# A change to a kernel

A Trainium2 kernel in raw Bass. Each change is traced through the code before it is run; then its result is given, and at the end why.

## The inputs

From the reference program:

~~~python
kernel_name = 'mk_perceiver_d1_seqx_r2_d1a2cd'
~~~

The reference program's inputs, by name, type and shape:

~~~text
x: float32 [8, 128, 512]
ctx_1024: float32 [8, 2048, 512]
L0_xattn_Wq: float32 [512, 512]
L0_xattn_Wk: float32 [512, 512]
L0_xattn_Wv: float32 [512, 512]
L0_xattn_Wo: float32 [512, 512]
L0_attn_key: float32 [1024, 2, 512]
L0_attn_value: float32 [1024, 2, 512]
L0_attn_in_w: float32 [1536, 512]
L0_attn_in_b: float32 [1536]
L0_attn_out_w: float32 [512, 512]
L0_attn_out_b: float32 [512]
L0_ffn_router_w: float32 [8, 512]
L0_ffn_w1: float32 [8, 512, 2048]
L0_ffn_w2: float32 [8, 2048, 512]
~~~

## The kernel

This version passes the check below. Parts that the changes do not touch are left out, as marked.

~~~python
import concourse.bass as bass
from concourse import mybir
from contextlib import ExitStack
from math import sqrt
f32 = mybir.dt.float32
f16 = mybir.dt.float16
bf16 = mybir.dt.bfloat16
i32 = mybir.dt.int32
u32 = mybir.dt.uint32
ALU = mybir.AluOpType
ACT = mybir.ActivationFunctionType
AX = mybir.AxisListType
P = 128
B, T, D = 8, 128, 512
S = 2048
H, HD = 16, 32
EC = D // P
# ... lines 18 to 22 left out
WSCALE = 1024.0
# ... lines 24 to 31 left out
class Steps:
    def __init__(self, eng, sem, base=0):
        self.eng, self.sem, self.base, self.n = eng, sem, base, 0
    def did(self, instruction):
        instruction.then_inc(self.sem, 1)
        self.n += 1
# ... lines 38 to 43 left out
    for sem, value in waits:
        eng.wait_ge(sem, value)
def cross_attention(nc, x, ctxT, wqT, wkT, wvT, woT, wiT, qoT, weights_q, wmax, wscale, x1, x1_stats, ident, ident16, ones, ones16):
    SLOTS = 4
    with ExitStack() as c:
        def sb(name, shape, dt):
            return c.enter_context(nc.sbuf_tensor(name, shape, dt))
        def sem(name):
            return c.enter_context(nc.semaphore(name))
# ... lines 53 to 66 left out
        xt_hi = sb("xt_hi", [P, EC, T], f16)
        xt_lo = sb("xt_lo", [P, EC, T], f16)
# ... lines 69 to 89 left out
        po = c.enter_context(nc.psum_tensor("po", [P, 512], f32))
# ... lines 91 to 103 left out
        xt_ready = sem("xt_ready")
# ... lines 105 to 126 left out
        ot_ready = sem("ot_ready")
        o_ready = sem("o_ready")
# ... lines 129 to 176 left out
        with nc.Block() as block:
            @block.sync
            def _(sp):
# ... lines 180 to 194 left out
                def stack_k(b, g):
# ... lines 196 to 199 left out
                    for row, part in ((0, k_hi), (HD, k_lo), (2 * HD, k_hi)):
                        for j in range(GH):
                            sp.dma_start(ks[row:row + HD, j, :], part[HD * j:HD * j + HD, :]).then_inc(ks_in, 16)
# ... lines 203 to 301 left out
            def _(act):
                def split_w(i):
                    act.wait_ge(w_in[i], 16)
                    act.activation(w_hi[:, W_ORDER[i]], w_stage[i], ACT.Copy, scale=WSCALE).then_inc(w_hi_ready, 1)
                def split_ctx(b, s):
# ... lines 307 to 309 left out
                    act.activation(ctx_hi[:, s // 2, 2 * (s % 2):2 * (s % 2) + 2, :], stage[:, s % SLOTS], ACT.Copy).then_inc(stage_hi, 1)
                def copy_v(b, half, n):
# ... lines 312 to 318 left out
                    act.activation(v_sb[:, half, 2 * n:2 * n + 2, :],
                                   proj[where % 2][:, :].rearrange("p (c d) -> p c d", c=2),
                                   ACT.Copy, scale=1.0 / WSCALE).then_inc(proj_act, 1)
                def split_k(b, g, kb):
# ... lines 323 to 326 left out
                    act.activation(k_hi[:, 512 * kb:512 * kb + 512], proj[where % 2][:, :], ACT.Copy,
                                   scale=1.0 / WSCALE).then_inc(proj_act, 1)
# ... lines 329 to 334 left out
                def set_row(b, g):
                    act.wait_ge(row_ready, 4 * b + g + 1)
                    act.activation(qs[QK:QKM, 4 * g:4 * g + 4, :],
                                   misc[QK:QKM, :].rearrange("p (j t) -> p j t", j=GH), ACT.Copy).then_inc(row_set, 1)
# ... lines 339 to 353 left out
                def split_xt(b):
                    act.wait_ge(xt_ready, b + 1)
                    act.activation(xt_hi[:, :, :], misc[:, :].rearrange("p (c t) -> p c t", c=EC), ACT.Copy).then_inc(xt_split_hi, 1)
                def split_q(b):
# ... lines 358 to 362 left out
                    act.activation(q_hi[:, :, :], misc[:, :].rearrange("p (g t) -> p g t", g=G), ACT.Copy,
                                   scale=1.0 / WSCALE).then_inc(q_split_hi, 1)
# ... lines 365 to 431 left out
            def _(dve):
                steps = Steps(dve, v_step)
                def split_w(i):
                    dve.wait_ge(w_hi_ready, i + 1)
                    dve.scalar_tensor_tensor(w_lo[:, W_ORDER[i]], w_stage[i], WSCALE, w_hi[:, W_ORDER[i]],
                                             ALU.mult, ALU.subtract).then_inc(w_lo_ready, 1)
                def split_ctx(b, s):
                    dve.wait_ge(stage_hi, 8 * b + s + 1)
                    at = (slice(None), s // 2, slice(2 * (s % 2), 2 * (s % 2) + 2))
                    dve.tensor_tensor(ctx_lo[at], stage[:, s % SLOTS], ctx_hi[at], ALU.subtract).then_inc(stage_lo, 1)
                def split_k(b, g, kb):
# ... lines 443 to 445 left out
                    dve.scalar_tensor_tensor(k_lo[part], proj[where % 2][:, :], 1.0 / WSCALE,
                                             k_hi[part], ALU.mult, ALU.subtract).then_inc(k_low, 1)
# ... lines 448 to 456 left out
                def normalise(b):
                    if not (isinstance(b, int) and b == 0):
                        dve.wait_ge(xt_ready, b)
                    dve.tensor_scalar(xn[:, :], x1[:, bass.ds(b, 1), :].rearrange("p a d -> p (a d)"),
                                      mv[:, bass.ds(b, 1), 0], rs[:, bass.ds(b, 1)],
                                      ALU.subtract, ALU.mult).then_inc(xn_ready, 1)
                def split_xt(b):
                    dve.wait_ge(xt_split_hi, b + 1)
                    dve.tensor_tensor(xt_lo[:, :, :], misc[:, :].rearrange("p (c t) -> p c t", c=EC), xt_hi[:, :, :],
                                      ALU.subtract).then_inc(xt_split_lo, 1)
                def split_q(b):
                    dve.wait_ge(q_split_hi, b + 1)
                    dve.scalar_tensor_tensor(q_lo[:, :, :], misc[:, :].rearrange("p (g t) -> p g t", g=G), 1.0 / WSCALE,
                                             q_hi[:, :, :], ALU.mult, ALU.subtract).then_inc(q_split_lo, 1)
# ... lines 471 to 493 left out
                def finish_group(b, g, steps):
# ... lines 495 to 501 left out
                    if g == 0 and not (isinstance(b, int) and b == 0):
                        dve.wait_ge(o_ready, b)
                    dve.tensor_tensor(ot[:, g, :], po[:, 0:T], rden[:, :], ALU.mult).then_inc(ot_ready, 1)
# ... lines 505 to 524 left out
                def add_x(b):
                    dve.wait_ge(o_ready, b + 1)
                    x_b = x1[:, bass.ds(b, 1), :].rearrange("p a d -> p (a d)")
                    dve.tensor_tensor(x_b, misc[:, :], x_b, ALU.add).then_inc(x1_ready, 1)
                def body(b, last, steps):
                    first = first_batch(b)
# ... lines 531 to 614 left out
            def _(pe):
# ... lines 616 to 663 left out
                def scores_for_max(b, g, kb):
# ... lines 665 to 671 left out
                    for j in range(GH):
                        rows = slice(HD * j, HD * j + HD)
# ... lines 674 to 707 left out
                def times_v(b, g, u):
                    w = 32 * b + UNITS * g + u
                    pe.wait_ge(e_ready, w + 1)
                    if u == 0:
                        if not (isinstance(b, int) and b == 0 and g == 0):
                            pe.wait_ge(ot_ready, 4 * b + g)
# ... lines 714 to 740 left out
                def transpose_xn(b):
# ... lines 742 to 746 left out
                    last.then_inc(xt_ready, 1)
# ... lines 748 to 759 left out
                def project_out(b):
                    pe.wait_ge(ot_ready, 4 * b + 4)
# ... lines 762 to 767 left out
                    last.then_inc(o_ready, 1)
# ... lines 769 to 782 left out
                def body(b, last):
                    first = first_batch(b)
# ... lines 785 to 849 left out
def constants(nc, ident, ident16, ones, ones16):
    with ExitStack() as c:
        zeroed = c.enter_context(nc.semaphore("zeroed"))
        made = c.enter_context(nc.semaphore("made"))
        with nc.Block() as block:
            @block.gpsimd
            def _(gp):
                gp.memset(ones[:, :], 1.0).then_inc(made, 1)
                gp.memset(ones16[:, :], 1.0).then_inc(made, 1)
                gp.memset(ident[:, :], 0.0).then_inc(zeroed, 1)
                gp.wait_ge(zeroed, 1)
                gp.affine_select(out=ident[:, :], in_=ident[:, :], compare_op=ALU.not_equal, fill=1.0, base=0,
                                 pattern=[[-1, P]], channel_multiplier=1).then_inc(zeroed, 1)
                gp.wait_ge(zeroed, 2)
                gp.tensor_copy(ident16[:, :], ident[:, :]).then_inc(made, 1)
                gp.wait_ge(made, 3)
E_, F = 8, 2048
TOPK = 2
# ... lines 868 to 873 stand in the diff
ROWS = [min(P, CAP - P * i) for i in range(CT)]
EARLY = 4
LOADED = 1
DROPPED = 4096.0
def quarter(w1, w2, e, s):
    kind, q = ORDER[s]
    src = (w1 if kind == "a" else w2)[bass.ds(e, 1), :, :].rearrange("a r n -> (a r) n")
# ... lines 881 to 883 left out
def split_high(act, stage, stage_in, w_hi, stage_hi, e, s):
    act.wait_ge(stage_in[s % NST], 16 * (2 * e + s // NST + 1))
    act.activation(w_hi[:, s], stage[:, s % NST], ACT.Copy, scale=WSCALE).then_inc(stage_hi, 1)
def split_low(dve, stage, w_hi, w_lo, stage_hi, stage_lo, e, s):
    dve.wait_ge(stage_hi, 8 * e + s + 1)
    dve.scalar_tensor_tensor(w_lo[:, s], stage[:, s % NST], WSCALE, w_hi[:, s],
                             ALU.mult, ALU.subtract).then_inc(stage_lo, 1)
def quantised_self_attention(nc, weights_q, wscale, in_b, out_b, w1, w2, stage, stage_in, x1, x1_stats, ident, ident16):
    NS = 2 * G
    GT = P // B
    MASK_ROWS = GT + 1
    Y_DVE = 3
    with ExitStack() as c:
        def sb(name, shape, dt):
            return c.enter_context(nc.sbuf_tensor(name, shape, dt))
        def sem(name):
            return c.enter_context(nc.semaphore(name))
# ... lines 901 to 906 left out
        xt_hi = sb("xt2_hi", [P, EC, B * T], f16)
        xt_lo = sb("xt2_lo", [P, EC, B * T], f16)
# ... lines 909 to 939 left out
        pb = c.enter_context(nc.psum_tensor("pb", [P, 4, 512], f32))
        pt = [pb[:, 2, :], pb[:, 3, :]]
# ... lines 942 to 946 left out
        xt_ready, xt_hi_ready, xt_lo_ready = sem("xt_ready2"), sem("xt_hi_ready2"), sem("xt_lo_ready2")
# ... lines 948 to 978 left out
        with nc.Block() as block:
            @block.sync
            def _(sp):
                sp.dma_start(wi_q[:, :, :, :], weights_q[:, 0:3, :, :]).then_inc(wi_in, 16)
                sp.dma_start(bqk[:, :], in_b[0:2 * D].rearrange("(c p) -> p c", p=P), allow_slow_non_contiguous=True).then_inc(bias_in, 16)
                sp.dma_start(bv[:, :], in_b[2 * D:3 * D].rearrange("(a d) -> a d", a=1).to_broadcast([P, D])).then_inc(bias_in, 16)
                sp.dma_start(qo_q[:, :, :], weights_q[:, 3, :, :]).then_inc(wo_in, 16)
                sp.dma_start(bo[:, :], out_b.rearrange("(a d) -> a d", a=1).to_broadcast([P, D])).then_inc(bias_in, 16)
                for s in range(NST):
                    sp.dma_start(stage[:, s], quarter(w1, w2, 0, s)).then_inc(stage_in[s], 16)
            @block.gpsimd
            def _(gp):
                def make_constants():
                    for n, value in enumerate((ROUND, -ROUND)):
                        gp.memset(rounds_up[:, n:n + 1], value).then_inc(masks_made, 1)
                    for n, value in enumerate((-512.0, -1.0)):
                        gp.tensor_scalar(pick[:, n, :], ident[:, :], value, 0.0, ALU.mult, ALU.add).then_inc(masks_made, 1)
# ... lines 996 to 999 left out
                    for j in range(GH):
                        rows = slice(HD * j, HD * j + HD)
# ... lines 1002 to 1004 left out
                        gp.tensor_scalar(mask_base[rows, :].rearrange("p (k t) -> p k t", k=B), own, extra, 1.0,
                                         ALU.subtract, ALU.mult).then_inc(masks_made, 1)
# ... lines 1007 to 1014 left out
                for t in range(B):
                    if t >= 2:
                        gp.wait_ge(xt_ready, t - 1)
# ... lines 1018 to 1026 left out
            def _(act):
                act.wait_ge(var_ready, 1)
                act.activation(std[:, :], var[:, :], ACT.Sqrt).then_inc(std_ready, 1)
                for t in range(B):
                    act.wait_ge(xt_ready, t + 1)
                    act.activation(xt_hi[:, :, T * t:T * t + T], pt[t % 2].rearrange("p (c t) -> p c t", c=EC), ACT.Copy).then_inc(xt_hi_ready, 1)
# ... lines 1033 to 1045 left out
                def copy_heads(s):
                    act.wait_ge(pv_done, s + 1)
                    act.activation(in_groups(heads[:, s // 2, :], s), whole(pb[:, s % 2, :]), ACT.Copy, scale=scale["x"][:, :]).then_inc(head_copied, 1)
# ... lines 1049 to 1068 left out
            def _(dve):
# ... lines 1070 to 1102 left out
                for t in range(B):
                    dve.wait_ge(xt_hi_ready, t + 1)
                    dve.tensor_tensor(xt_lo[:, :, T * t:T * t + T], pt[t % 2].rearrange("p (c t) -> p c t", c=EC),
                                      xt_hi[:, :, T * t:T * t + T], ALU.subtract).then_inc(xt_lo_ready, 1)
# ... lines 1107 to 1150 left out
                dve.scalar_tensor_tensor(m_lo[:, :], m_hi[:, :], -512.0, pt[0][:, 0:P], ALU.mult, ALU.add).then_inc(m_split, 1)
                def invert(s):
# ... lines 1153 to 1155 left out
                    dve.reciprocal(rden[:, s % 2, :], pt[0][:, 0:P]).then_inc(rden_ready, 1)
                def normalise(s):
# ... lines 1158 to 1160 left out
                    dve.tensor_tensor(h_s, whole(pt[1]), h_s, ALU.mult).then_inc(head_ready, 1)
# ... lines 1162 to 1186 left out
                first = y[:, 0:Y_DVE, :]
# ... lines 1188 to 1194 left out
            def _(pe):
# ... lines 1196 to 1202 left out
                def transpose_xn(t):
                    pe.wait_ge(xn_ready, t + 1)
                    if t >= 2:
                        pe.wait_ge(xt_lo_ready, t - 1)
                    for e in range(EC):
                        last = pe.transpose(pt[t % 2][:, P * e:P * e + P], xn[:, t % 2, P * e:P * e + P], ident[:, :])
                    last.then_inc(xt_ready, 1)
                transpose_xn(0)
                pe.wait_ge(wi_in, 16)
                for t in range(B):
                    if t + 1 < B:
                        transpose_xn(t + 1)
                    pe.wait_ge(xt_lo_ready, t + 1)
# ... lines 1216 to 1237 left out
                def mask_others(out):
                    for j in range(GH):
                        rows = slice(HD * j, HD * j + MASK_ROWS)
                        pe.matmul(out[:, j, :], mask_l[rows, :], mask_r[rows, :, :].rearrange("p a n -> p (a n)"),
                                  start=True, stop=False, tile_position=(HD * j, 0))
                def scores_for_max(s):
# ... lines 1244 to 1250 left out
                    for i in range(4):
                        for j in range(GH):
                            rows = slice(HD * j, HD * j + HD)
# ... lines 1254 to 1256 left out
                def scores_transposed(s):
# ... lines 1258 to 1262 left out
                    for i in range(4):
                        at = 4 * s + i
                        for j in range(GH):
                            rows = slice(HD * j, HD * j + HD)
                            pe.matmul(pa[:, j, P * i:P * i + P], k_int[rows, s // 2, group(s, i)],
                                      q_int[rows, s // 2, group(s, i)], start=False, stop=False, tile_position=(HD * j, 0))
                        for n, m_part in enumerate((m_hi, m_lo)):
                            for j in range(GH):
                                rows = slice(HD * j, HD * j + HD)
# ... lines 1272 to 1298 left out
                def widen(s):
# ... lines 1300 to 1302 left out
                    for i in range(4):
                        for j in range(GH):
                            rows = slice(HD * j, HD * j + HD)
# ... lines 1306 to 1312 left out
                pe.transpose(pt[0][:, 0:P], mx[:, :, :, :].rearrange("p j s i -> p (j s i)"), ident[:, :]).then_inc(m_turned, 1)
# ... lines 1314 to 1333 left out
def route_and_experts(nc, rwT, w1, w2, stage, w_hi, w_lo, stage_in, stage_hi, stage_lo, x1, slot_i, gates, last_i, last_row, last_rows, xbuf,
                      obuf, out, ident):
    TH = B // 2
    with ExitStack() as c:
        def sb(name, shape, dt):
            return c.enter_context(nc.sbuf_tensor(name, shape, dt))
        def sem(name):
            return c.enter_context(nc.semaphore(name))
# ... lines 1342 to 1361 left out
        before = sb("before", [P, B, E_], f16)
        rank_e = sb("rank_e", [P, B, E_], f32)
        masked = sb("masked", [P, TOPK, B, E_], f32)
# ... lines 1365 to 1368 left out
        send_i = sb("send_i", [P, TOPK, B], i32)
        gap = sb("gap", [P, B], f32)
        e2 = sb("e2", [P, B], f32)
        blank = sb("blank", [P, 2], f32)
# ... lines 1373 to 1386 stand in the diff
        final = sb("final", [P, CT, D], f32)
        ph = [c.enter_context(nc.psum_tensor(f"ph{i}", [P, 512], f32)) for i in range(2)]
        po = [c.enter_context(nc.psum_tensor(f"po3_{i}", [P, 512], f32)) for i in range(EC)]
        pt = [c.enter_context(nc.psum_tensor(f"ptx{i}", [P, 512], f32)) for i in range(2)]
        turned = [pt[0], pt[1], ph[0]]
# ... lines 1392 to 1399 stand in the diff
        low = [pt[0], pt[1], ph[0], ph[1]]
        xg_in = sem("xg_in")
        xt_ready, xt_hi_ready, xt_lo_ready = sem("xg_t_ready"), sem("xg_hi_ready"), sem("xg_lo_ready")
        a_ready = sem("a_ready")
        a_done = sem("a_done")
        h_step, h_ready = sem("h_step"), sem("h_ready")
# ... lines 1406 to 1412 stand in the diff
        step, summed, stored = sem("step5"), sem("summed"), sem("stored")
        final_in, final_ready, final_out = sem("final_in"), sem("final_ready"), sem("final_out")
        rows_out = out.rearrange("b t d -> (b t) d")
        fold_ready = sem("fold_ready")
        share_ready = sem("share_ready")
        share_read = sem("share_read")
        rw_in, zeroed, filled = sem("rw_in"), sem("zeroed3"), sem("filled")
# ... lines 1420 to 1425 left out
        both_ready, rank_ready, gap_ready, exp_ready, send_ready, sent = (
            sem(n) for n in ("both_ready", "rank_ready", "gap_ready", "exp_ready3", "send_ready", "sent"))
        def wait_used(eng, e, s):
# ... lines 1429 to 1431 left out
            else:
                eng.wait_ge(b_done, 4 * (e - 1) + q + 1)
        with nc.Block() as block:
            @block.sync
            def _(sp):
                def load(e, s):
                    if not isinstance(e, int):
                        sp.compute_val(e * (D * F) * 4)
                    wait_each(sp, (stage_hi, 8 * e + s - NST + 1), (stage_lo, 8 * e + s - NST + 1))
                    sp.dma_start(stage[:, s % NST], quarter(w1, w2, e, s)).then_inc(stage_in[s % NST], 16)
# ... lines 1442 to 1449 stand in the diff
                    sp.dma_start(last_rows[P * i:P * i + ROWS[i], :], blank[0:ROWS[i], :]).then_inc(filled, 16)
                for s in range(NST, 8):
                    load(0, s)
                with nc.Fori(1, E_, engines=(mybir.EngineType.SP,), hint_back_edge=True) as e:
                    for s in range(8):
                        load(e, s)
                for t in range(B):
                    sp.wait_ge(summed, t + 1)
                    sp.dma_start(out[t], x1[:, t, :]).then_inc(stored, 16)
# ... lines 1459 to 1472 stand in the diff
                    load_x(e + 1)
                    store(e)
                gp.memset(rw[:, :, :], 0.0).then_inc(zeroed, 1)
                gp.memset(zeros[:, :], 0.0).then_inc(zeroed, 1)
# ... lines 1477 to 1480 left out
                gp.iota(expert_i[:, :], [[1, E_]], base=0, channel_multiplier=0).then_inc(made, 1)
                gp.wait_ge(made, 3)
                gp.affine_select(out=upper[:, :], in_=ones_sq[:, :], compare_op=ALU.is_gt, fill=0.0, base=0,
                                 pattern=[[1, P]], channel_multiplier=-1).then_inc(made, 1)
                gp.iota(place_i[:, :], [[1, CAP]], base=1, channel_multiplier=0).then_inc(made, 1)
                gp.wait_ge(made, 5)
                gp.tensor_copy(place[:, :], place_i[:, :]).then_inc(made, 1)
# ... lines 1488 to 1494 stand in the diff
                    for k in range(TOPK):
                        gp.indirect_dma_start(xbuf, bass.IndirectOffsetOnAxis(ap=send_i[:, k, t:t + 1], axis=0),
                                              xn3[:, t, :], None, bounds_check=E_ * CAP - 1, oob_is_err=False).then_inc(sent, 16)
                gp.wait_ge(sent, 16 * B * TOPK)
                body(0)
                gp.wait_ge(send_ready, 3)
                gp.memset(final[:, :, :], 0.0).then_inc(whose_set, 1)
                gp.memset(whose[:, :, :], DROPPED).then_inc(whose_set, 1)
                for t in range(B):
                    gp.indirect_dma_start(last_rows, bass.IndirectOffsetOnAxis(ap=last_i[:, t:t + 1], axis=0),
                                          last_row[:, t, :], None, bounds_check=CAP - 1, oob_is_err=False).then_inc(sent, 16)
                gp.wait_ge(sent, 16 * B * (TOPK + 1))
                gp.wait_ge(whose_set, 2)
                for i in range(CT):
# ... lines 1509 to 1515 stand in the diff
                                              bass.IndirectOffsetOnAxis(ap=slot_i[:, k, t:t + 1], axis=0)).then_inc(got[t // 4], 16)
                gp.wait_ge(whose_ready, 3)
                gp.wait_ge(stored, 16 * B)
                for i in range(CT):
                    gp.indirect_dma_start(final[:, i, :], None, rows_out,
                                          bass.IndirectOffsetOnAxis(ap=whose_i[:, i:i + 1], axis=0),
                                          bounds_check=B * T - 1, oob_is_err=False).then_inc(final_in, 16)
                for i in range(CT):
                    gp.wait_ge(final_ready, i + 1)
                    gp.indirect_dma_start(rows_out, bass.IndirectOffsetOnAxis(ap=whose_i[:, i:i + 1], axis=0),
                                          final[:, i, :], None, bounds_check=B * T - 1, oob_is_err=False).then_inc(final_out, 16)
                gp.wait_ge(final_out, 16 * CT)
            @block.scalar
            def _(act):
                def split(e, s):
                    if not (isinstance(e, int) and e == 0):
                        wait_used(act, e, s)
                    split_high(act, stage, stage_in, w_hi, stage_hi, e, s)
                def silu(e, q, chunks=range(4)):
                    for f in chunks:
                        n = 16 * e + 4 * q + f
                        act.wait_ge(a_ready, n + 1)
                        if not (isinstance(e, int) and e == 0 and q == 0 and f < 2):
                            act.wait_ge(h_ready, n - 1)
                        act.activation(hf[:, f % 2, :], ph[f % 2][:, 0:CAP], ACT.Silu, scale=1.0 / WSCALE).then_inc(a_done, 1)
# ... lines 1541 to 1561 stand in the diff
                    silu(e, 2)
                    if not last:
                        split(e + 1, 2)
                    silu(e, 3)
                    if not last:
                        for s in (3, 4, 5):
                            split(e + 1, s)
                        split_x(e + 1, range(EC))
                        split(e + 1, 6)
                def read_shares(half):
                    act.wait_ge(share_ready, TH * half + TH)
                    act.activation(shares[:, TH * half:TH * half + TH, :], ps[half][:, :].rearrange("p (t n) -> p t n", t=TH),
                                   ACT.Copy).then_inc(share_read, 1)
# ... lines 1575 to 1578 left out
                for t in range(B):
# ... lines 1580 to 1582 left out
                    act.activation(xt[:, t % 2], pt[t % 2][:, :].rearrange("p (c t) -> p c t", c=EC), ACT.Copy).then_inc(xt_read, 1)
# ... lines 1584 to 1608 left out
            def _(dve):
                def split(e, s):
                    split_low(dve, stage, w_hi, w_lo, stage_hi, stage_lo, e, s)
                def split_h(e, q, chunks=range(4)):
                    if 0 in chunks and not (isinstance(e, int) and e == 0 and q < 2):
                        dve.wait_ge(b_done, 4 * e + q - 1)
                    for f in chunks:
# ... lines 1616 to 1620 left out
                        dve.tensor_tensor(h_lo[:, at, :], hf[:, f % 2, :], h_hi[:, at, :], ALU.subtract).then_inc(h_ready, 1)
                def split_x(e, chunks):
                    for i in chunks:
                        if isinstance(e, int) and e == 0:
                            dve.wait_ge(xt_ready, i + 1)
# ... lines 1626 to 1639 stand in the diff
                    dve.scalar_tensor_tensor(x1[:, t, :], pair[:, t, 0, :], gates[:, 0, t:t + 1], x1[:, t, :],
                                             ALU.mult, ALU.add).then_inc(step, 1)
                    dve.wait_ge(step, t + 2)
                    dve.scalar_tensor_tensor(x1[:, t, :], pair[:, t, 1, :], gates[:, 1, t:t + 1], x1[:, t, :],
                                             ALU.mult, ALU.add).then_inc(summed, 1)
                def body(e, last):
                    split_h(e, 0)
                    split(e, 7)
                    split_h(e, 1)
                    if last:
                        dve.wait_ge(whose_in, 16 * CT)
# ... lines 1651 to 1653 left out
                    if not last:
                        split(e + 1, 0)
                        split(e + 1, 1)
                    split_h(e, 2)
                    if last:
                        for t in range(5):
                            add_pairs(t)
                        for f in range(4):
                            split_h(e, 3, range(f, f + 1))
                            if f < 3:
# ... lines 1664 to 1675 stand in the diff
                    steps.wait()
                def send_rows(half):
                    ts = slice(TH * half, TH * half + TH)
                    for k in range(TOPK):
                        steps.did(dve.tensor_tensor(masked[:, k, ts, :], hot[:, k, ts, :], rank_e[:, ts, :], ALU.mult))
                    steps.wait()
                    do(dve.tensor_reduce(rank[:, :, ts], masked[:, :, ts, :], AX.X, ALU.add))
                    do(dve.tensor_scalar(keep[:, :, ts], rank[:, :, ts], float(CAP), None, ALU.is_lt))
                    do(dve.tensor_scalar(slot[:, :, ts], rank[:, :, ts], float(CAP - 1), None, ALU.min))
                    do(dve.scalar_tensor_tensor(slot[:, :, ts], chosen[:, :, ts], float(CAP), slot[:, :, ts], ALU.mult, ALU.add))
                    do(dve.tensor_scalar(send[:, :, ts], keep[:, :, ts], -DROPPED, DROPPED, ALU.mult, ALU.add))
                    do(dve.tensor_tensor(send[:, :, ts], send[:, :, ts], slot[:, :, ts], ALU.add))
                    dve.tensor_copy(send_i[:, :, ts], send[:, :, ts]).then_inc(send_ready, 1)
                def weigh_rows():
# ... lines 1690 to 1692 left out
                    do(dve.tensor_tensor(gates[:, 1, :], gates[:, 0, :], e2[:, :], ALU.mult))
                    do(dve.tensor_tensor(gates[:, :, :], gates[:, :, :], keep[:, :, :], ALU.mult))
                    in_last = hot[:, :, :, E_ - 1]
                    do(dve.tensor_scalar(other[:, :, :], in_last, -1.0, 1.0, ALU.mult, ALU.add))
                    do(dve.tensor_tensor(late[:, :, :], gates[:, :, :], in_last, ALU.mult))
                    do(dve.tensor_tensor(last_row[:, :, 1], late[:, 0, :], late[:, 1, :], ALU.add))
                    dve.tensor_copy(last_row[:, :, 0], token_i[:, :])
                    do(dve.tensor_tensor(late[:, 0, :], in_last[:, 0, :], in_last[:, 1, :], ALU.add))
                    do(dve.tensor_scalar(late[:, 0, :], late[:, 0, :], -DROPPED, DROPPED, ALU.mult, ALU.add))
                    do(dve.tensor_tensor(late[:, 0, :], late[:, 0, :], rank_e[:, :, E_ - 1], ALU.add))
# ... lines 1703 to 1709 stand in the diff
                for t in range(B):
                    steps.did(dve.bn_stats(st[:, t, :], x1[:, t, :]))
                steps.wait()
                for t in range(B):
                    steps.did(dve.bn_aggr(mv[:, t, :], st[:, t, :]))
# ... lines 1715 to 1718 left out
                for t in range(B):
                    dve.tensor_scalar(xn3[:, t, :], x1[:, t, :], mv[:, t, 0:1], rs[:, t:t + 1],
                                      ALU.subtract, ALU.mult).then_inc(xn_ready, 1)
# ... lines 1722 to 1724 left out
                for t in range(B):
                    dve.wait_ge(xn_hi_ready, t + 1)
                    dve.tensor_tensor(xn_lo[:, t, :], xn3[:, t, :], xn_hi[:, t, :], ALU.subtract).then_inc(picked, 1)
                for half in range(2):
# ... lines 1729 to 1737 left out
                    dve.tensor_tensor(gap[:, ts], top[:, ts, 1], top[:, ts, 0], ALU.subtract).then_inc(gap_ready, 1)
# ... lines 1739 to 1762 left out
                split(0, 2)
                split_h(0, 1)
                split(0, 3)
                split(0, 4)
                split_h(0, 2)
                split(0, 5)
                split(0, 6)
                split_h(0, 3)
# ... lines 1771 to 1786 stand in the diff
            @block.tensor
# ... lines 1788 to 1815 stand in the diff
                        wait_split(e, s)
                        if q == 0:
                            pe.wait_ge(xt_hi_ready, EC * e + EC)
                            pe.wait_ge(xt_lo_ready, EC * e + EC)
                    for f in chunks:
                        n = 16 * e + 4 * q + f
                        if not (isinstance(e, int) and e == 0 and q == 0 and f < 2):
                            pe.wait_ge(a_done, n - 1)
                        n_mm = 0
                        for w_part, x_part in mm_terms(w_hi, w_lo, xt_hi, xt_lo):
                            for i in range(EC):
                                last = pe.matmul(ph[f % 2][:, 0:CAP], w_part[:, s, i, P * f:P * f + P], x_part[:, i, :],
                                                 start=n_mm == 0, stop=n_mm == 3 * EC - 1)
                                n_mm += 1
                        last.then_inc(a_ready, 1)
                def output(e, q, chunks):
                    s = SLOT["b", q]
                    if 0 in chunks:
                        wait_split(e, s)
                        if q == 0 and not (isinstance(e, int) and e == 0):
                            pe.wait_ge(ot_ready, EC * e)
                    for f in chunks:
                        pe.wait_ge(h_ready, 16 * e + 4 * q + f + 1)
                        at = 4 * (q % 2) + f
                        for i in range(EC):
                            for n, (w_part, h_part) in enumerate(mm_terms(w_hi, w_lo, h_hi, h_lo)):
                                last = pe.matmul(po[i][:, 0:CAP], w_part[:, s, f, P * i:P * i + P], h_part[:, at, :],
                                                 start=q == 0 and f == 0 and n == 0, stop=q == FQ - 1 and f == 3 and n == 2)
                    if 3 in chunks:
                        last.then_inc(b_done, 1)
                def last_output(e):
# ... lines 1847 to 1849 left out
                    for i in range(EC):
                        for f in range(4):
                            at = 4 * ((FQ - 1) % 2) + f
                            for n, (w_part, h_part) in enumerate(mm_terms(w_hi, w_lo, h_hi, h_lo)):
                                last = pe.matmul(po[i][:, 0:CAP], w_part[:, s, f, P * i:P * i + P], h_part[:, at, :],
                                                 start=False, stop=f == 3 and n == 2)
                        last.then_inc(b_done, 1)
                        if i:
                            turn_column(e, i - 1)
# ... lines 1859 to 1865 stand in the diff
                        last = pe.transpose(turned[i][0:ROWS[i], P * j:P * j + P], ot_sb[:, j, P * i:P * i + ROWS[i]], ident[:, :])
                        if j == EC - 1:
                            last.then_inc(o_turned, 1)
                def pick_rows():
                    for i in range(EC):
                        for x_part, bank in ((xn_hi, po[i]), (xn_lo, low[i])):
# ... lines 1872 to 1877 left out
                        last.then_inc(xt_ready, 1)
# ... lines 1879 to 1891 left out
                def rank_tokens(half):
# ... lines 1893 to 1897 left out
                    pe.wait_ge(before_ready, TH * half + TH - 1)
# ... lines 1899 to 1901 left out
                for t in range(B):
# ... lines 1903 to 1905 left out
                    for e in range(EC):
                        last = pe.matmul(ps[t // TH][HD * e:HD * e + HD, T * (t % TH):T * (t % TH) + T], rw[:, e, :], xt[:, t % 2, e, :],
                                         start=True, stop=True, tile_position=(0, HD * e))
                    last.then_inc(share_ready, 1)
                    if t == TH + 1:
                        pe.wait_ge(fold_ready, 1)
                        add_shares(0)
                rank_tokens(0)
                add_shares(1)
# ... lines 1915 to 1930 stand in the diff
                    hidden(e, 3)
                    output(e, 2, range(4))
# ... lines 1933 to 1949 stand in the diff
    with ExitStack() as c:
        def sb(name, shape, dt):
            return c.enter_context(nc.sbuf_tensor(name, shape, dt))
        x1 = sb("x1", [P, B, D], f32)
        ident = sb("ident", [P, P], f32)
# ... lines 1955 to 1958 left out
        gates = sb("gates", [P, TOPK, B], f32)
# ... lines 1960 to 1966 left out
        stage_in = [c.enter_context(nc.semaphore(f"w_in{i}")) for i in range(NST)]
        stage_hi, stage_lo = (c.enter_context(nc.semaphore(n)) for n in ("w_hi_ready", "w_lo_ready"))
        with nc.sbuf_tensor("stage_w", [P, NST, EC, 512], f32) as stage:
            quantised_self_attention(nc, weights_q, wscale, in_b, out_b, w1, w2, stage, stage_in, x1, x1_stats,
                                     ident, ident16)
            with nc.sbuf_tensor("w_hi3", [P, 8, EC, 512], f16) as w_hi, nc.sbuf_tensor("w_lo3", [P, 8, EC, 512], f16) as w_lo:
                split = (stage, w_hi, w_lo, stage_in, stage_hi, stage_lo)
                route_and_experts(nc, rwT, w1, w2, *split, x1, slot_i, gates, last_i, last_row, last_rows, xbuf, obuf, out, ident)
def kernel(x, ctx_1024, L0_xattn_Wq, L0_xattn_Wk, L0_xattn_Wv, L0_xattn_Wo, L0_attn_key, L0_attn_value,
           L0_attn_in_w, L0_attn_in_b, L0_attn_out_w, L0_attn_out_b, L0_ffn_router_w, L0_ffn_w1, L0_ffn_w2):
# ... lines 1977 to 1987 stand in the diff
    args = [nc.dram_tensor(n, a.shape, mybir.dt.from_np(a.dtype), kind="ExternalInput").ap() for n, a in arrays.items()]
    args.append(nc.dram_tensor("out_x", (B, T, D), f32, kind="ExternalOutput").ap())
    build_block(nc, *args)
    return run_bass_kernel_spmd(nc, [arrays], core_ids=[0]).results[0]["out_x"]
~~~

## The check

Each version is built for the chip and then run in the instruction-level simulator with its race detector on. The run must end, and the outputs must be finite and agree with the reference within bounds. A version can fail by a data race, a semaphore race, a deadlock, NaN or inf, wrong values, a read of memory that it has not written, or a refusal by the build. The simulator fills memory that was never written with NaN and refuses most reads of bytes that still belong to an earlier tile. The race detector takes semaphore waits and drains, with what follows from them, as order. Queue order serves between TensorE's matmuls and transposes, except in the row-tile case below; on another engine it does not order a compute instruction's write after an earlier compute instruction's read, whatever the distance. It also counts as data races, when nothing orders them, two engines on one PSUM bank and 32-partition quadrant, reads included; two matmuls from different row tiles of one tiling mode into one bank and quadrant; and two Pool instructions in which different Q7 cores both read or both write the same 16 partitions, the cores being counted from each operand's start partition. A wait on an engine's compute instruction covers its earlier compute instructions. Most reads of SBUF or PSUM bytes last written under another tensor's name are refused, padding included.

## Change 1, to the kernel above

~~~diff
--- before.py
+++ after.py
@@ -868,6 +868,8 @@
 CAP = int(1.25 * B * T * TOPK / E_) + 1
 FQ = F // 512
 CT = -(-CAP // P)
+TB = -(-CAP // HD)
+PAD = HD * TB - CAP
 NST = 4
 ORDER = [("a", 0), ("a", 1), ("b", 0), ("a", 2), ("b", 1), ("a", 3), ("b", 2), ("b", 3)]
 SLOT = {item: s for s, item in enumerate(ORDER)}
@@ -1373,14 +1375,14 @@
         token_i = sb("token_i", [P, B], i32)
         other = sb("other", [P, TOPK, B], f32)
         late = sb("late", [P, TOPK, B], f32)
-        xg = sb("xg", [P, CT, D], f32)
+        xg = sb("xg", [P, TB, P], f32)
+        turned_x = sb("turned_x", [P, EC, HD * TB], f32)
         xt_hi = sb("xt3_hi", [P, EC, CAP], f16)
         xt_lo = sb("xt3_lo", [P, EC, CAP], f16)
         hf = sb("hf", [P, 2, CAP], f32)
         h_hi = sb("h_hi", [P, 8, CAP], f16)
         h_lo = sb("h_lo", [P, 8, CAP], f16)
-        ot_sb = sb("ot_sb", [P, EC, CAP], f32)
-        o_sb = sb("o_sb", [P, CT, D], f32)
+        o_sb = sb("o_sb", [P, TB, P], f32)
         pair = sb("pair", [P, B, TOPK, D], f32)
         whose = sb("whose", [P, CT, 2], f32)
         whose_i = sb("whose_i", [P, CT], i32)
@@ -1392,8 +1394,9 @@
         pick = h_lo
         place_i = hf[:, 0, :].bitcast(i32)
         zeros = final[:, 0, :]
-        xt = xg[:, 0:2, :].rearrange("p a (c t) -> p a c t", c=EC)
-        shares = o_sb[:, 0:2, :].rearrange("p a (b t) -> p (a b) t", b=TH)
+        xt = xg[:, 0:2 * EC, :].rearrange("p (a c) t -> p a c t", c=EC)
+        shares = o_sb[:, 0:B, :]
+        ot_sb = turned_x[:, :, 0:CAP]
         halves = pair[:, :, 1, :].bitcast(f16)
         xn_hi, xn_lo = halves[:, :, 0:D], halves[:, :, D:2 * D]
         ps, pl, pr = po[2:4], ph[0], ph[1]
@@ -1406,7 +1409,7 @@
         b_done = sem("b_done")
         ot_ready = sem("ot_sb_ready")
         o_turned = sem("o_turned")
-        o_ready, o_stored = sem("o_sb_ready"), sem("o_stored")
+        o_stored = sem("o_stored")
         whose_in, whose_ready = sem("whose_in"), sem("whose_ready")
         whose_set = whose_ready
         got = [sem(f"got{t}") for t in range(2)]
@@ -1442,8 +1445,8 @@
                 sp.wait_ge(zeroed, 1)
                 sp.dma_start(rw[:, :, 0:E_], rwT.rearrange("(c p) e -> p c e", p=P)).then_inc(rw_in, 16)
                 sp.wait_ge(zeroed, 2)
-                for r in range(CAP, E_ * CAP, P):
-                    n = min(P, E_ * CAP - r)
+                for r in range(CAP, E_ * CAP + PAD, P):
+                    n = min(P, E_ * CAP + PAD - r)
                     sp.dma_start(xbuf[r:r + n, :], zeros[0:n, :]).then_inc(filled, 16)
                 sp.wait_ge(zeroed, 4)
                 for i in range(CT):
@@ -1459,14 +1462,14 @@
             @block.gpsimd
             def _(gp):
                 def load_x(e):
-                    for i in range(CT):
-                        row = e * CAP + P * i
-                        gp.dma_start(xg[0:ROWS[i], i, :], xbuf[bass.ds(row, ROWS[i]), :]).then_inc(xg_in, 16)
+                    rows = xbuf[bass.ds(e * CAP, HD * TB), :].rearrange("(b i) d -> i b d", i=HD)
+                    for r in range(EC):
+                        gp.dma_start(xg[HD * r:HD * r + HD, :, :], rows[:, :, P * r:P * r + P]).then_inc(xg_in, 16)
                 def store(e):
-                    gp.wait_ge(o_ready, CT * e + CT)
-                    for i in range(CT):
-                        row = e * CAP + P * i
-                        gp.dma_start(obuf[bass.ds(row, ROWS[i]), :], o_sb[0:ROWS[i], i, :]).then_inc(o_stored, 16)
+                    gp.wait_ge(ot_ready, EC * e + EC)
+                    rows = obuf[bass.ds(e * CAP, HD * TB), :].rearrange("(b i) d -> i b d", i=HD)
+                    for r in range(EC):
+                        gp.dma_start(rows[:, :, P * r:P * r + P], o_sb[HD * r:HD * r + HD, :, :]).then_inc(o_stored, 16)
                 def body(e):
                     if not (isinstance(e, int) and e == 0):
                         gp.wait_ge(xt_ready, EC * e + EC)
@@ -1488,7 +1491,7 @@
                 for t in range(B):
                     gp.wait_ge(xn_ready, t + 1)
                     gp.tensor_copy(xn_hi[:, t, :], xn3[:, t, :]).then_inc(xn_hi_ready, 1)
-                gp.wait_ge(filled, 16 * (-(-(E_ - 1) * CAP // P) + CT))
+                gp.wait_ge(filled, 16 * (-(-((E_ - 1) * CAP + PAD) // P) + CT))
                 for t in range(B):
                     if t % TH == 0:
                         gp.wait_ge(send_ready, t // TH + 1)
@@ -1509,7 +1512,7 @@
                     gp.dma_start(whose[0:ROWS[i], i, :], last_rows[P * i:P * i + ROWS[i], :]).then_inc(whose_in, 16)
                 with nc.Fori(1, E_ - 1, engines=(mybir.EngineType.Pool,), hint_back_edge=True) as e:
                     body(e)
-                gp.wait_ge(o_stored, 16 * CT * (E_ - 1))
+                gp.wait_ge(o_stored, 16 * EC * (E_ - 1))
                 for t in range(B):
                     for k in range(TOPK):
                         gp.indirect_dma_start(pair[:, t, k, :], None, obuf,
@@ -1541,21 +1544,12 @@
                 def split_x(e, chunks):
                     for i in chunks:
                         act.wait_ge(xt_ready, EC * e + i + 1)
-                        bank = po[i] if isinstance(e, int) and e == 0 else pt[i % 2]
-                        act.activation(xt_hi[:, i, :], bank[:, 0:CAP], ACT.Copy).then_inc(xt_hi_ready, 1)
-                def read_out(e, i):
-                    act.wait_ge(o_turned, CT * e + i + 1)
-                    if i == 0 and not (isinstance(e, int) and e == 0):
-                        act.wait_ge(o_stored, 16 * CT * e)
-                    act.activation(o_sb[0:ROWS[i], i, :], pt[i % 2][0:ROWS[i], :], ACT.Copy).then_inc(o_ready, 1)
+                        rows = po[i] if isinstance(e, int) and e == 0 else turned_x[:, i, :]
+                        act.activation(xt_hi[:, i, :], rows[:, 0:CAP], ACT.Copy).then_inc(xt_hi_ready, 1)
                 def body(e, last):
                     silu(e, 0)
-                    read_out(e - 1, 0)
-                    read_out(e - 1, 1)
                     split(e, 7)
-                    silu(e, 1, range(1))
-                    read_out(e - 1, 2)
-                    silu(e, 1, range(1, 4))
+                    silu(e, 1)
                     if not last:
                         split(e + 1, 0)
                         split(e + 1, 1)
@@ -1626,14 +1620,22 @@
                             dve.tensor_copy(xt_lo[:, i, :], low[i][:, 0:CAP]).then_inc(xt_lo_ready, 1)
                             continue
                         dve.wait_ge(xt_hi_ready, EC * e + i + 1)
-                        dve.tensor_tensor(xt_lo[:, i, :], pt[i % 2][:, 0:CAP], xt_hi[:, i, :], ALU.subtract).then_inc(xt_lo_ready, 1)
-                def read_out(e, by_column):
+                        dve.tensor_tensor(xt_lo[:, i, :], turned_x[:, i, 0:CAP], xt_hi[:, i, :], ALU.subtract).then_inc(xt_lo_ready, 1)
+                def turn_x(e):
+                    dve.wait_ge(xg_in, 16 * EC * e)
+                    for i in range(EC):
+                        dve.transpose(turned_x[:, i, :].rearrange("p (b t) -> p b t", t=HD),
+                                      xg[:, :, HD * i:HD * i + HD]).then_inc(xt_ready, 1)
+                def turn_out(e):
                     dve.wait_ge(b_done, 4 * e + 4)
                     if not (isinstance(e, int) and e == 0):
-                        dve.wait_ge(o_turned, CT * e)
+                        dve.wait_ge(o_stored, 16 * EC * e)
                     for i in range(EC):
-                        if by_column and i:
-                            dve.wait_ge(b_done, 4 * e + 4 + i)
+                        dve.transpose(o_sb[:, :, HD * i:HD * i + HD],
+                                      po[i][:, 0:HD * TB].rearrange("p (b t) -> p b t", t=HD)).then_inc(ot_ready, 1)
+                def read_columns(e):
+                    for i in range(EC):
+                        dve.wait_ge(b_done, 4 * e + 4 + i)
                         dve.tensor_scalar(ot_sb[:, i, :], po[i][:, 0:CAP], 1.0 / WSCALE, None, ALU.mult).then_inc(ot_ready, 1)
                 def add_pairs(t):
                     dve.wait_ge(got[t // 4], 64 * TOPK)
@@ -1664,12 +1666,16 @@
                                 add_pairs(5 + f)
                     else:
                         split(e + 1, 2)
+                        turn_x(e + 1)
                         split_h(e, 3)
                         for s in (3, 4, 5):
                             split(e + 1, s)
                         split_x(e + 1, range(EC))
                         split(e + 1, 6)
-                    read_out(e, last)
+                    if last:
+                        read_columns(e)
+                    else:
+                        turn_out(e)
                 steps = Steps(dve, v_step)
                 def do(instruction):
                     steps.did(instruction)
@@ -1703,7 +1709,10 @@
                     dve.tensor_copy(last_i[:, :], late[:, 0, :])
                     do(dve.tensor_tensor(slot[:, :, :], slot[:, :, :], other[:, :, :], ALU.mult))
                     dve.tensor_copy(slot_i[:, :, :], slot[:, :, :])
-                    dve.tensor_tensor(gates[:, :, :], gates[:, :, :], other[:, :, :], ALU.mult).then_inc(send_ready, 1)
+                    dve.scalar_tensor_tensor(gates[:, :, :], gates[:, :, :], 1.0 / WSCALE, other[:, :, :],
+                                             ALU.mult, ALU.mult).then_inc(send_ready, 1)
+                for i in range(2):
+                    steps.did(dve.memset(po[i][:, CAP:HD * TB], 0.0))
                 do(dve.tensor_tensor(fold[:, :], ident[:, 0:E_], ident[:, HD:HD + E_], ALU.add))
                 do(dve.tensor_tensor(fold[:, :], fold[:, :], ident[:, 2 * HD:2 * HD + E_], ALU.add))
                 dve.tensor_tensor(fold[:, :], fold[:, :], ident[:, 3 * HD:3 * HD + E_], ALU.add).then_inc(fold_ready, 1)
@@ -1771,16 +1780,18 @@
                 split(0, 7)
                 split(1, 0)
                 split(1, 1)
+                turn_x(1)
                 split_x(1, range(EC))
                 weigh_rows()
-                for s in range(2, 7):
+                split(1, 2)
+                turn_out(0)
+                for s in range(3, 7):
                     split(1, s)
-                read_out(0, False)
                 with nc.Fori(1, E_ - 1, engines=(mybir.EngineType.DVE,), hint_back_edge=True) as e:
                     body(e, False)
                 body(E_ - 1, True)
                 for i in range(CT):
-                    dve.wait_ge(o_turned, CT * (E_ - 1) + i + 1)
+                    dve.wait_ge(o_turned, i + 1)
                     dve.wait_ge(final_in, 16 * CT)
                     dve.scalar_tensor_tensor(final[0:ROWS[i], i, :], turned[i][0:ROWS[i], :], whose[0:ROWS[i], i, 1:2],
                                              final[0:ROWS[i], i, :], ALU.mult, ALU.add).then_inc(final_ready, 1)
@@ -1788,28 +1799,6 @@
             def _(pe):
                 def wait_split(e, s):
                     wait_each(pe, (stage_hi, 8 * e + s + 1), (stage_lo, 8 * e + s + 1))
-                def transpose_x(e, chunks):
-                    for i in chunks:
-                        if i == 0:
-                            pe.wait_ge(xg_in, 16 * CT * e)
-                            if not (isinstance(e, int) and e < 2):
-                                pe.wait_ge(o_ready, CT * (e - 1))
-                            elif e == 1:
-                                pe.wait_ge(xt_lo_ready, EC)
-                        if i >= 2:
-                            pe.wait_ge(xt_lo_ready, EC * e + i - 1)
-                        for j in range(CT):
-                            last = pe.transpose(pt[i % 2][:, P * j:P * j + ROWS[j]], xg[0:ROWS[j], j, P * i:P * i + P],
-                                                ident[0:ROWS[j], 0:ROWS[j]])
-                        last.then_inc(xt_ready, 1)
-                def transpose_out(e, i):
-                    if i == 0:
-                        pe.wait_ge(ot_ready, EC * e + EC)
-                    if i == 2:
-                        pe.wait_ge(o_ready, CT * e + 1)
-                    for j in range(EC):
-                        last = pe.transpose(pt[i % 2][0:ROWS[i], P * j:P * j + P], ot_sb[:, j, P * i:P * i + ROWS[i]], ident[:, :])
-                    last.then_inc(o_turned, 1)
                 def hidden(e, q, chunks=range(4)):
                     s = SLOT["a", q]
                     if 0 in chunks:
@@ -1859,7 +1848,6 @@
                     turn_column(e, EC - 1)
                 def turn_column(e, j):
                     if j == 0:
-                        pe.wait_ge(o_ready, CT * e)
                         pe.wait_ge(a_done, 16 * e + 16)
                     pe.wait_ge(ot_ready, EC * e + j + 1)
                     for i in range(CT):
@@ -1915,16 +1903,8 @@
                 rank_tokens(1)
                 pick_rows()
                 def body(e, last):
-                    first = isinstance(e, int) and e == 0
-                    hidden(e, 0, range(2))
-                    if not first:
-                        transpose_out(e - 1, 0)
-                        transpose_out(e - 1, 1)
-                    hidden(e, 0, range(2, 4))
-                    hidden(e, 1, range(1))
-                    if not first:
-                        transpose_out(e - 1, 2)
-                    hidden(e, 1, range(1, 4))
+                    hidden(e, 0)
+                    hidden(e, 1)
                     output(e, 0, range(4))
                     hidden(e, 2)
                     output(e, 1, range(4))
@@ -1933,17 +1913,14 @@
                     if last:
                         last_output(e)
                     else:
-                        transpose_x(e + 1, range(2))
-                        output(e, 3, range(2))
-                        transpose_x(e + 1, range(2, 4))
-                        output(e, 3, range(2, 4))
+                        output(e, 3, range(4))
                 body(0, False)
                 with nc.Fori(1, E_ - 1, engines=(mybir.EngineType.PE,), hint_back_edge=True) as e:
                     body(e, False)
                 body(E_ - 1, True)
 def build_block(nc, x, ctxT, wqT, wkT, wvT, woT, wiT, in_b, qoT, out_b, rwT, w1, w2, out):
-    xbuf = nc.dram_tensor("xbuf", [E_ * CAP, D], f32).ap()
-    obuf = nc.dram_tensor("obuf", [(E_ - 1) * CAP, D], f32).ap()
+    xbuf = nc.dram_tensor("xbuf", [E_ * CAP + PAD, D], f32).ap()
+    obuf = nc.dram_tensor("obuf", [(E_ - 1) * CAP + PAD, D], f32).ap()
     weights_q = nc.dram_tensor("weights_q", [P, 4, EC, 512], f16).ap()
     wmax = nc.dram_tensor("wmax", [P, 2], f32).ap()
     last_rows = nc.dram_tensor("last_rows", [CAP, 2], f32).ap()
@@ -1977,11 +1954,16 @@
     import numpy as np
     import concourse.bacc as bacc
     from concourse.bass_utils import run_bass_kernel_spmd
+    def in_blocks(a):
+        return a.reshape(*a.shape[:-1], EC, EC, HD).swapaxes(-3, -2).reshape(a.shape)
+    w1_rows, w2 = np.asarray(L0_ffn_w1).swapaxes(1, 2), np.asarray(L0_ffn_w2)
+    w1_rows = np.concatenate([w1_rows[:1], in_blocks(w1_rows[1:])])
+    w2 = np.concatenate([in_blocks(w2[:-1]), w2[-1:]])
     arrays = {
         "x": x, "ctxT": np.asarray(ctx_1024).transpose(0, 2, 1), "wqT": np.asarray(L0_xattn_Wq).T,
         "wkT": np.asarray(L0_xattn_Wk).T, "wvT": np.asarray(L0_xattn_Wv).T, "woT": np.asarray(L0_xattn_Wo).T,
         "wiT": np.asarray(L0_attn_in_w).T, "in_b": L0_attn_in_b, "qoT": np.asarray(L0_attn_out_w).T,
-        "out_b": L0_attn_out_b, "rwT": np.asarray(L0_ffn_router_w).T, "w1": L0_ffn_w1, "w2": L0_ffn_w2,
+        "out_b": L0_attn_out_b, "rwT": np.asarray(L0_ffn_router_w).T, "w1": w1_rows.swapaxes(1, 2), "w2": w2,
     }
     arrays = {f"in_{n}": np.ascontiguousarray(a) for n, a in arrays.items()}
     nc = bacc.Bacc("TRN2", target_bir_lowering=False, num_devices=1)
~~~

### Trace

1. Hunks in order.
 - Constants: TB and PAD. CAP = int(1.25·8·128·2/8)+1 = 321, CT = 3, ROWS = 128, 128, 65, TB = 11, PAD = 352−321 = 31.
 - Buffers: `xg` and `o_sb` become [P,11,128]. `turned_x` [P,4,352] is new, `ot_sb` becomes a view, and the views `xt` and `shares` are rewritten. `o_ready` goes.
 - SP: the zero fill grows by 31 rows.
 - Pool: `load_x` and `store` use four DMAs of [32,11,128]; the `filled` expression and the `o_stored` total change.
 - ACT: `read_out` goes; `split_x` reads `turned_x`.
 - DVE: `turn_x`, `turn_out`, `read_columns`, a memset of `po[0:2]`, gates scaled by 1/WSCALE, a new order of calls.
 - PE: `transpose_x`, `transpose_out` and their waits go, as does the `o_ready` wait in `turn_column`.
 - DRAM: `xbuf` and `obuf` gain 31 rows. Host: weights permuted in blocks.

2. Space and views. Old: 6144 + 5136 + 6144 = 17424 bytes per partition. New: 3·5632 = 16896, less. `xg[:, 0:2 * EC, :]` as (a c) t gives [P,2,4,128], and `o_sb[:, 0:B, :]` gives [P,8,128], the same shapes as before.

3. Fill count. range(321, 2599, 128) has 18 trips, the last with n = 2599−321−17·128 = 102. The wait uses ceil((7·321+31)/128) = ceil(2278/128) = 18, plus CT. They agree. `load_x(7)` reads rows 2247 to 2598, the last row of `xbuf`. Rows from 321 up are all zeroed before the scatter, so the padding read is always of written bytes.

4. Is the element order right? `load_x` sets xg[32r+i, b, c] = X[32b+i, 128r+c]. The Trainium skill's VectorE page gives the engine's transpose as independent 32×32 blocks. So turned_x[32r+c, i, 32b+n] = X[32b+n, 128r+32i+c]. Chunk i, partition 32r+c must meet the weight row of dimension 128r+32i+c. `in_blocks` moves (r,i,c) to (i,r,c), which puts that row at 128i+32r+c. It is applied to `w1_rows[1:]`, and expert 0 takes its rows through `pick_rows` in plain order. These match.

5. Output order. With `in_blocks(w2[:-1])`, po[i][32r+c, n] is column 128r+32i+c. `turn_out` puts it at o_sb[32r+n', b, 32i+c], and `store` sends quarter r to columns 128r onward: column 128r+32i+c. Correct. The last expert keeps plain w2 and goes through `read_columns`, also correct.

6. Scale. `turn_out` leaves a factor of 1024, which the new gates line removes. `late`, and from it `last_row`, read the gates before that line, and `read_columns` divides by WSCALE itself. No factor is doubled or lost.

7. Does `turn_out` read unwritten PSUM? It reads po[i][:, 0:352], while matmuls write 0:321. For i = 0, 1 the new memset writes 321:352. For i = 2, 3, `ps = po[2:4]`, and the share matmuls write each `T * (t % TH)` block for all four `HD * e` groups, so all 512 columns are written under the same tensor. This relies on `rw[:, e, :]` being 32 wide; its allocation is left out, but `gp.memset(rw[:, :, :], 0.0)` followed by a load of `0:E_` fits a padded width. The old copy `ps[half][:, :]` already read all of that bank.

8. Does the memset collide with PE? It stands at the start of the DVE stream, on banks `po[0]` and `po[1]`. PE's first writes there are in `pick_rows`, which needs DVE's later results (`picked`, ranks). The increments count in `v_step`, and the next `do` waits for them. Early PE work uses `pt` and `po[2:4]`, other banks.

9. xt_ready now has two producers. PE gives 4 in `pick_rows`, DVE gives 4 in each `turn_x`. DVE has waited for `xt_ready, i + 1` up to 4 in `split_x(0)` before `turn_x(1)`, so its increments follow PE's. ACT's waits for 1 to 4 cannot be met early.

10. xg handshake. Body(0) loads expert 1: xg_in = 64. `turn_x(1)` waits 16·4·1 = 64. Pool's body(1) waits xt_ready ≥ 8, reached after `turn_x(1)`, then loads expert 2: 128. At e = 6 it loads expert 7: 448 = 16·4·7. Only one load is in flight under each threshold, so the skill's warning on DMAs sharing a semaphore is met. The old `xt` readers on PE precede the ranks, `send_ready` and the scatter.

11. Can `turn_x(e+1)` overwrite `turned_x` while `split_x(e)` still reads it? In the body it follows `split_h(e, 2)`, whose wait is b_done ≥ 4e+1. That needs output(e,0), after hidden(e,0), which waited for xt_hi_ready and xt_lo_ready ≥ 4e+4. `read_columns(7)` is held by b_done ≥ 32 in the same way.

12. Removed PE transposes once delayed xt_ready until after hidden(e,3). Can `split_x(e+1)` overwrite xt_hi or xt_lo early? In the body ACT issues it after `silu(e, 3)`, which waits a_ready 16e+16. For e = 0 part of the ACT code is left out, but `turn_x(1)` follows `split_h(0, 3)` on DVE, whose inputs come from all of hidden(0). DVE's own part comes after xt_hi_ready.

13. po and o_sb reuse. `turn_out(e)` waits b_done 4e+4; PE's output(e+1,0) waits ot_ready 4(e+1). `o_sb` is rewritten only after o_stored ≥ 64e. `shares` in `o_sb` was read by PE long before b_done 4.

14. Overlapping stores: store(e) writes rows 321e to 321e+351, whose last 31 belong to expert e+1. Could the junk land last? `turn_out(e+1)` waits o_stored ≥ 64(e+1), all of store(e) landed; store(e+1) waits ot_ready after that. The right rows land last. The gathers wait 16·4·7 = 448.

15. Deadlock. DVE at `turn_x(1)` needs Pool's scatter, fed by earlier `send_rows`. Pool in store(0) needs `turn_out(0)`, which follows `weigh_rows` and split(1,2) and needs only b_done 4. PE body(0) needs nothing from those. In body(e), Pool's load_x(e+1) follows store(e−1), released by `turn_out(e-1)` in the preceding trip. No cycle appears.

16. Last expert. ot_ready stands at 28; `turn_column` waits 28+j+1. b_done is 31 before `last_output`, then 32 to 35, as `read_columns` waits. o_turned now counts only these three, matching `i + 1`. The `pt` banks were last read before hidden(0), through xt_lo_ready; `ph[0]` is covered by a_done 16e+16.

17. Operands. DVE reads PSUM fp32 and writes SBUF, with 32-column blocks and a legal partition start. The skill does not say how a three-dimensional pattern or fp32 fares in this transpose; nothing printed forbids it.

18. No fault was found. The riskiest access is the store padding onto the next expert's rows, closed by `dve.wait_ge(o_stored, 16 * EC * e)`; next is the PSUM padding, closed by the memset and the share matmuls. The residual doubt is the transpose's handling of its patterns. The forecast is a pass.

Verdict before the run: it passes the check (chance of passing: 82 in 100).

### Result

The version passed the check. It also gave the right result on a Trainium2 chip.

## Why change 1 passed

A near version read memory that it had not written, or went out of bounds:

~~~text
RuntimeError: Attempt to read data for psum tensor po3_0 (id: 10) accessed memory that's potentially conflicting with
  - pa (line 941, 
~~~

From that version to this one:

~~~diff
--- before.py
+++ after.py
@@ -1712,4 +1712,6 @@
                     dve.scalar_tensor_tensor(gates[:, :, :], gates[:, :, :], 1.0 / WSCALE, other[:, :, :],
                                              ALU.mult, ALU.mult).then_inc(send_ready, 1)
+                for i in range(2):
+                    steps.did(dve.memset(po[i][:, CAP:HD * TB], 0.0))
                 do(dve.tensor_tensor(fold[:, :], ident[:, 0:E_], ident[:, HD:HD + E_], ALU.add))
                 do(dve.tensor_tensor(fold[:, :], fold[:, :], ident[:, 2 * HD:2 * HD + E_], ALU.add))
~~~

The easiest break is in `turn_out`. With CAP = 321 and `HD * TB` = 352, it reads `po[i][:, 0:HD * TB]`, while the expert matmuls write only `po[i][:, 0:CAP]`; columns 321 to 351 need another writer.

For `po[2]` and `po[3]` the share matmuls write columns 0 to 511, since `ps` is `po[2:4]`. For `po[0]` and `po[1]` the only printed writer is `steps.did(dve.memset(po[i][:, CAP:HD * TB], 0.0))`. The PSUM page says `first_mm` clears status bits, not data, so the zeros survive the later matmuls.

The near version lacked just that memset. Its message refuses a read of `po3_0`, the name of `po[0]`, because bytes conflict with `pa`, an earlier PSUM tensor: the padding was last written under another name. The reading instruction is not named; it is likely the first transpose of `turn_out(0)`. The deciding rule is the stated check, padding included.

On a chip the near version was not run. By the code, its stale columns would be moved, not computed with. They land in `obuf` rows that the next `store` overwrites or, after expert 6, in the PAD rows, outside the slots of experts 0 to 6.

The trace in hindsight. The forecast was right. Step 7 decided it: it asked who writes columns 321 to 351 of each `po` bank and found the memset for two banks and the share matmuls for the other two.

Step 7 leaned on the 32-wide shape of `rw`, whose allocation is left out. Step 9 leaned on the place of the `split_x(0, ...)` call, also left out. Step 8 did not state why the zeros outlive `first_mm`; the PSUM page supplies that.

The pass settles for the simulator, and the chip run for the chip, step 17's doubt whether the transpose takes these three-dimensional fp32 patterns.

To carry over. When a read of a PSUM bank is widened to a whole number of 32-column blocks, find for every bank the write under the current tensor's name that covers the added columns. Banks in one loop may have different writers.
